# A change to a kernel

A Trainium2 kernel in raw Bass. Each change is traced through the code before it is run; then its result is given, and at the end why.

## The inputs

From the reference program:

~~~python
kernel_name = 'mk_xattn_ffn_d1_seqx_r8_934b3d'
~~~

The reference program's inputs, by name, type and shape:

~~~text
x: float32 [64, 64, 128]
ctx_1024: float32 [64, 64, 128]
L0_xattn_Wq: float32 [128, 128]
L0_xattn_bq: float32 [128]
L0_xattn_Wk: float32 [128, 128]
L0_xattn_bk: float32 [128]
L0_xattn_Wv: float32 [128, 128]
L0_xattn_bv: float32 [128]
L0_xattn_Wo: float32 [128, 128]
L0_xattn_bo: float32 [128]
L0_ffn_shared_w1: float32 [256, 128]
L0_ffn_shared_w2: float32 [128, 256]
L0_ffn_expert_w1: float32 [8, 256, 128]
L0_ffn_expert_w2: float32 [8, 128, 256]
L0_ffn_router_w: float32 [8, 128]
L0_ffn_ln_gamma: float32 [128]
L0_ffn_ln_beta: float32 [128]
~~~

## The kernel

This version passes the check below. Parts that the changes do not touch are left out, as marked.

~~~python
from contextlib import ExitStack
import concourse.bass as bass
from concourse import mybir
ALU = mybir.AluOpType
ACT = mybir.ActivationFunctionType
X = mybir.AxisListType.X
F32 = mybir.dt.float32
F16 = mybir.dt.float16
BF16 = mybir.dt.bfloat16
I32 = mybir.dt.int32
P = 128
D = 128
S = 64
HEADS, HD = 16, 8
QUADS = HEADS // 4
TILE = 128
CH = 256
NB = CH // S
EXPERTS = 8
FE = 256
BLOCKS = EXPERTS + 1
# ... lines 22 to 38 stand in the diff
    qk_dram = nc.dram_tensor("qk_terms", (SLOTS3, 2, 4, P, CH), F16).ap()
    by_expert = nc.dram_tensor("rows_by_expert", (EXPERTS * TOKENS, ROW), F32).ap()
    with ExitStack() as stack:
        def sb(name, shape, dt=F32):
            return stack.enter_context(nc.sbuf_tensor(name, shape, dt))
        def sem(name):
            return stack.enter_context(nc.semaphore(name))
        ident = sb("ident", [P, P])
# ... lines 47 to 49 left out
        woT = wts[:, 3 * P:4 * P]
        bo_row = wts[:, 4 * P:5 * P]
        rwT = wts[:, 5 * P:5 * P + EXPERTS]
        b_col = wts[:, 5 * P + 8:5 * P + 10]
        bv_col = wts[:, 5 * P + 10:5 * P + 11]
        ln_col = wts[:, 5 * P + 11:5 * P + 13]
# ... lines 56 to 58 left out
        w_sign = sb("w_sign", [P, WB, 2, FE], F16)
        w_over = sb("w_over", [P, 2, 2, FE], F16)
        w2_two = sb("w2_two", [P, 2, 2, D])
        ones = sb("ones", [P, P])
        thr1 = sb("thr1", [P, WB, FE])
        thr2 = sb("thr2", [P, WB, D])
# ... lines 65 to 71 stand in the diff
        x_res = sb("x_res", [P, 2, 2, D])
        stats = sb("stats", [P, 2, 6])
# ... lines 74 to 90 left out
        attn = sb("attn", [P, 2, 2, HEADS, HD])
        attnT = sb("attnT", [P, CH])
        stats2 = sb("stats2", [P, 2, 6])
        mv2 = sb("mv2", [P, 2, 2])
# ... lines 95 to 101 stand in the diff
        first = sb("first", [P, 2])
        onehot_b = sb("onehot_b", [P, 2, EXPERTS], BF16)
# ... lines 104 to 109 left out
        before = sb("before", [P, P], BF16)
# ... lines 111 to 116 left out
        part_no = sb("part_no", [P, 1])
        cnt = sb("cnt", [P, EXPERTS])
        over = sb("over", [P, EXPERTS, NT])
# ... lines 120 to 136 left out
        valid = sb("valid", [P, SLOTS])
        sl_ec = sb("sl_ec", [P, SLOTS])
        sl_base = sb("sl_base", [P, SLOTS])
        tab = sb("tab", [1, 2, SLOTS], I32)
        in_rows = sb("in_rows", [P, ROWBUFS, 2, ROW])
# ... lines 142 to 149 stand in the diff
        banks = [stack.enter_context(nc.psum_tensor(f"bank{i}", [P, 512], F32)) for i in range(8)]
        A = banks[0:2]
        ST = banks[2:4]
# ... lines 153 to 159 stand in the diff
        x_loaded = [sem(f"x_loaded{i}") for i in range(4)]
        c_loaded = [sem(f"c_loaded{i}") for i in range(4)]
# ... lines 162 to 164 left out
        region_cleared = sem("region_cleared")
        scattered = [sem("scattered0"), sem("scattered1")]
        rows_loaded = [sem("rows_loaded0"), sem("rows_loaded1")]
        rows_free = sem("rows_free")
        out_stored = [sem("out_stored0"), sem("out_stored1")]
# ... lines 170 to 179 left out
        weights_done = sem("weights_done")
# ... lines 181 to 190 left out
        max_done = [sem("max_done0"), sem("max_done1")]
# ... lines 192 to 194 left out
        e_done = [sem("e_done0"), sem("e_done1")]
        av_done = sem("av_done")
        rden_done = sem("rden_done")
        attn_done = sem("attn_done")
        attn_turned = sem("attn_turned")
        attnT_ready = sem("attnT_ready")
        y_done = sem("y_done")
        res_ready = sem("res_ready")
        x2_done = sem("x2_done")
# ... lines 204 to 207 left out
        hT_ready = sem("hT_ready")
        logits_done = sem("logits_done")
        shifted_done = sem("shifted_done")
# ... lines 211 to 213 left out
        dest_done = sem("dest_done")
# ... lines 215 to 219 left out
        st2_chain = sem("st2_chain")
# ... lines 221 to 226 stand in the diff
        o_chain = sem("o_chain")
# ... lines 228 to 233 left out
        f1_done = sem("f1_done")
# ... lines 235 to 241 stand in the diff
        def chunks(eng, body):
            for c in range(LATE):
                body(c, c % 2, c)
        def twos(c, r, shift):
            return (c + (shift + 2 - (r + shift) % 2)) * 8
# ... lines 247 to 250 left out
        def v_sums(hp):
# ... lines 252 to 259 stand in the diff
        def steps(eng, body):
            for u in range(4):
                body(u, u % ROWBUFS, u)
            with eng.Fori(4, STEPS - 4 - (ROWBUFS - 1), ROWBUFS) as u:
                for j in range(ROWBUFS):
# ... lines 265 to 269 left out
        def _(sp):
            def load_x(g):
                lo, hi = GROUPS[g]
                sp.dma_start(x_all[:, lo:hi].rearrange("p c t d -> p (c t d)"), x_in[:, lo * CH:hi * CH]).then_inc(x_loaded[g], 16)
            def load_c(g):
                lo, hi = GROUPS[g]
# ... lines 276 to 313 left out
            sp.wait_ge(k_zeroed, 1)
# ... lines 315 to 317 left out
            sp.wait_ge(k_zeroed, 2)
            load_terms(1)
            load_ffn_weights(1)
# ... lines 321 to 327 stand in the diff
                    load_c(3)
# ... lines 329 to 334 left out
                if has(k + 2):
                    if k == 0:
# ... lines 337 to 342 stand in the diff
            def body(u, m, k):
                if k >= 2:
                    sp.wait_ge(h_turned, u - 1)
                    carry_waits(sp)
                sp.wait_ge(rows_free, u + 1)
                carry_waits(sp)
# ... lines 349 to 355 stand in the diff
        def _(pool):
            n = [0]
            def then(ins):
                n[0] += 1
                ins.then_inc(pchain, 1)
                pool.wait_ge(pchain, n[0])
# ... lines 362 to 387 left out
            then(nc.gpsimd.memset(tri8[:], 1.0))
            nc.gpsimd.affine_select(out=tri8[:], in_=tri8[:], compare_op=ALU.is_ge, fill=0.0, base=0,
                                    pattern=[[1, EXPERTS], [-1, EXPERTS]], channel_multiplier=0)
# ... lines 391 to 397 stand in the diff
            x_scale(3, 1, 3)
            nc.gpsimd.memset(k_t[:, 2], 0.0).then_inc(k_zeroed, 1)
            pool.wait_ge(bo_ready, 1)
            def scale2(c, k):
# ... lines 402 to 404 left out
                nc.gpsimd.tensor_tensor(rstd2[:, :], w2var[:, :], minus_half[:, :], ALU.pow).then_inc(rstd2_done, 1)
            def add_seen(c, k):
# ... lines 407 to 409 left out
                nc.gpsimd.tensor_tensor(seen2[:, :], seen[:, :], onehot_b[:, 0, :], ALU.add).then_inc(seen_chain, 1)
# ... lines 411 to 416 stand in the diff
                if k >= 2:
                    pool.wait_ge(scattered[r], twos(c, r, -2) * 2)
                nc.gpsimd.iota(rows[:, r, :, TOKEN], pattern=[[TILE, 2]], base=c * CH, channel_multiplier=1,
                               allow_small_or_imprecise_dtypes=True).then_inc(token_done, 1)
            def scatter(c, r, k):
                pool.wait_ge(dest_done, c + 1)
                if k == 0:
                    pool.wait_ge(region_cleared, EXPERTS * 16)
# ... lines 425 to 427 left out
                for i in range(2):
                    nc.gpsimd.indirect_dma_start(by_expert, bass.IndirectOffsetOnAxis(ap=dest[:, r, i:i + 1], axis=0),
                                                 rows[:, r, i, :], None).then_inc(scattered[r], 16)
            def body(c, r, k):
                if has(k + 4):
                    x_scale(c + 4, r, k + 4)
                if has(k - 1):
                    if k >= 3:
                        pool.wait_ge(x2_done, c - 2)
                    nc.gpsimd.tensor_tensor(x_res[:, 1 - r], x_all[:, c - 1], b_row[:, :].unsqueeze(1).to_broadcast([P, 2, D]),
                                            ALU.add).then_inc(res_ready, 1)
                if has(k - 2):
                    add_seen(c - 2, k - 2)
# ... lines 441 to 446 stand in the diff
            def store_rows(u, m, k):
# ... lines 448 to 458 stand in the diff
        def _(pe):
            mm, tr = nc.tensor.matmul, nc.tensor.transpose
            def turn_x(c, r, k):
                pe.wait_ge(xn_ready, c + 1)
                if k >= 5:
                    pe.wait_ge(x2_done, c - 4)
                for i in range(2):
                    last = tr(M0[:, i * P:(i + 1) * P], xn[:, r, i, :], ident[:, :])
                last.then_inc(x_turned, 1)
            def proj_q(c, r):
                pe.wait_ge(xT_ready, c + 1)
                mm(M0[:, 0:CH], wT[:, 0, :], xT[:, r, :], start=True, stop=True).then_inc(q_proj, 1)
# ... lines 471 to 474 left out
            def proj_v(c, before_it):
                before_it()
                for b in range(NB):
                    src = c_t[:, c, b * S:(b + 1) * S]
                    for hp in range(2):
                        last = mm(M1[64 * hp:64 * hp + 64, b * 64:(b + 1) * 64], src, wT[:, 2, 64 * hp:64 * hp + 64], start=True, stop=True,
                                  skip_group_check=True)
# ... lines 482 to 499 left out
            def scores_st(T, i, hh):
# ... lines 501 to 504 left out
                for pr in range(4):
# ... lines 506 to 509 left out
                    for b in range(2):
                        t0 = i * TILE + b * S
                        last = mm(ST[hh][:, pr * 128 + b * S:pr * 128 + (b + 1) * S],
# ... lines 513 to 515 left out
            def attend(T, r, i):
                for hh in range(2):
                    pe.wait_ge(e_done[hh], T + 1)
                if T >= 1:
                    pe.wait_ge(attn_done, T)
                for pair in range(HEADS // 2):
                    for b in range(2):
                        last = mm(AV[64 * b:64 * b + 64, pair * 2 * VW:(pair + 1) * 2 * VW], e_t[:, i, pair // 4, pair % 4, b, :],
                                  v_t[:, r, 2 * i + b, pair].rearrange("p a b -> p (a b)"), start=True, stop=True,
                                  skip_group_check=True)
                last.then_inc(av_done, 1)
            def turn_attn(c, r, before_it):
                pe.wait_ge(attn_done, (c + 1) * 2)
# ... lines 529 to 541 stand in the diff
                before_it()
                for i in range(2):
                    last = tr(M1[:, i * P:(i + 1) * P], rows[:, r, i, 0:D], ident[:, :])
                last.then_inc(n2_turned, 1)
            def route(c, before_it):
# ... lines 547 to 553 stand in the diff
                pe.wait_ge(onehot_done, c + 1)
                if k >= 3:
                    pe.wait_ge(seen_done, c)
                before_it()
                mm(M2[:, 0:EXPERTS], before[:, :], onehot_b[:, 0, :], start=True, stop=False)
                mm(M2[:, 0:EXPERTS], ones_b[:, :], seen[:, :], start=False, stop=True)
                mm(M2[:, EXPERTS:2 * EXPERTS], before[:, :], onehot_b[:, 1, :], start=True, stop=False)
                mm(M2[:, EXPERTS:2 * EXPERTS], ones_b[:, :], onehot_b[:, 0, :], start=False, stop=False)
                mm(M2[:, EXPERTS:2 * EXPERTS], ones_b[:, :], seen[:, :], start=False, stop=True).then_inc(pos_done, 1)
            nothing = lambda: None
            def sums(e, bank):
                pe.wait_ge(w_abs_done, e + 1)
                mm(bank[:, 0:FE], ones[:, :], w_abs[:, e % WB, 0, :], start=True, stop=True, skip_group_check=True)
                for n in range(2):
                    mm(bank[:, FE:FE + D], ones[:, :], w_abs[:, e % WB, 1, n * D:(n + 1) * D], start=(n == 0), stop=(n == 1),
                       skip_group_check=True)
                for n in range(2):
# ... lines 571 to 576 stand in the diff
            pe.wait_ge(zeros_ready, 1)
            warm_up(4)
            pe.wait_ge(wts_loaded, 16)
            proj_k(0, 0, nothing)
# ... lines 581 to 585 left out
            mm(M2[:, 0:D], bv_col[:, 0:1].to_broadcast([P, P]), woT[:, :], start=True, stop=True).then_inc(bv_proj, 1)
# ... lines 587 to 600 left out
            pe.wait_ge(bo_ready, 1)
# ... lines 602 to 607 stand in the diff
                    turn_x(c + 3, 1 - r, k + 3)
                if has(k + 1):
                    proj_v(c + 1, lambda: pe.wait_ge(attnT_ready, c - 1) if has(k - 2)
# ... lines 611 to 651 left out
                if has(k - 1):
                    proj_o(c - 1, lambda: pe.wait_ge(q_lo_done, c + 4) if has(k + 3)
                           else pe.wait_ge(x2_done, c - 1))
# ... lines 655 to 657 left out
                if has(k + 1):
                    turn_negmax(c * 2 + 2, 0, lambda: pe.wait_ge(dest_done, c - 1) if has(k - 2)
                                else pe.wait_ge(negmaxT_ready, c * 2 + 2))
            chunks(pe, body)
# ... lines 662 to 668 stand in the diff
                r = m % 2
                pe.wait_ge(rows_loaded[m % 2], twos(u, m % 2, 0) * 2)
                if k >= 2:
                    pe.wait_ge(h32_done, u - 1)
                for i in range(2):
                    last = tr(XT[r][:, i * TILE:(i + 1) * TILE], in_rows[:, m, i, 0:D], ident[:, :])
                last.then_inc(h_turned, 1)
# ... lines 676 to 718 stand in the diff
        def _(act):
            fn = nc.scalar.activation
            def normalise(c, r, k):
# ... lines 722 to 724 left out
                for i in range(2):
                    last = fn(xn[:, r, i, :], x_all[:, c, i, :], ACT.Identity, bias=nmr[:, r, i:i + 1], scale=rstd[:, r, i:i + 1])
                last.then_inc(xn_ready, 1)
# ... lines 728 to 751 left out
            def keep_v(c, r, k):
# ... lines 753 to 755 left out
                for hp in range(2):
                    fn(v_part(r, hp), v_sums(hp), ACT.Copy).then_inc(v_done, 1)
            def keep_negmaxT(T, i, k):
                act.wait_ge(negmax_turned, T + 1)
                if k >= 1:
                    for hh in range(2):
                        act.wait_ge(st_done[hh], T - 1)
                fn(negmaxT[:, i, :], M2[:, :].bitcast(BF16)[:, 0:P], ACT.Copy).then_inc(negmaxT_ready, 1)
            def exponentials(T, i, k, hh):
                act.wait_ge(st_done[hh], T + 1)
                if k >= 2:
                    act.wait_ge(av_done, T - 1)
# ... lines 768 to 777 stand in the diff
            act.wait_ge(vconsts, 2)
# ... lines 779 to 794 left out
            def body(c, r, k):
# ... lines 796 to 799 left out
                if has(k + 3):
# ... lines 801 to 818 stand in the diff
                if k + 1 in LATER:
# ... lines 820 to 822 left out
                    exponentials(c * 2 + 1, 1, 2 * k + 1, 0)
# ... lines 824 to 845 stand in the diff
                r = m % 2
                experts = [act.value_load(tab[0:1, 1, bass.ds(u * 2 + i, 1)], min_val=0, max_val=EXPERTS - 1) for i in range(2)]
                if k + 1 < STEPS:
                    keep_h(u + 1, 1 - r, k + 1)
                silus(u, r, k, experts)
# ... lines 851 to 854 left out
        def _(dve):
            n = [0]
            v = nc.vector
            def then(ins):
                n[0] += 1
                ins.then_inc(chain, 1)
                dve.wait_ge(chain, n[0])
# ... lines 862 to 868 stand in the diff
                for r in range(2):
                    v.memset(v_part(r, hp, HD, VW), 1.0)
            v.engine_nop().then_inc(vconsts, 1)
            def x_moments(c, r, k):
                dve.wait_ge(x_loaded[group_of(k)], 16)
                for i in range(2):
                    v.bn_stats(stats[:, i, :], x_all[:, c, i, :]).then_inc(st_chain, 1)
# ... lines 876 to 898 left out
            def maxima(T, i, k, hh):
# ... lines 900 to 902 left out
                v.tensor_reduce(negmax[:, i, 8 * hh:8 * hh + 8], A[hh][:, :].rearrange("p (a b) -> p a b", b=S),
                                X, ALU.max, negate=True).then_inc(max_done[hh], 1)
            av = AV[:, 0:HEADS * VW].rearrange("p (h d) -> p h d", d=VW)
            def denominators(T):
                dve.wait_ge(av_done, T + 1)
                v.reciprocal(rden[:, :], av[:, :, HD]).then_inc(rden_done, 1)
            def divide(T, r, i):
                dve.wait_ge(rden_done, T + 1)
                v.tensor_tensor(attn[:, r, i], av[:, :, 0:HD], rden[:, :].unsqueeze(2).to_broadcast([P, HEADS, HD]),
                                ALU.mult).then_inc(attn_done, 1)
# ... lines 913 to 926 stand in the diff
                for i in range(2):
                    dve.wait_ge(st2_chain, c * 4 + 1 + i)
                    carry_waits(dve)
                    v.bn_aggr(mv2[:, i, :], stats2[:, i, :]).then_inc(st2_chain, 1)
# ... lines 931 to 940 stand in the diff
            def pick_top(c):
                dve.wait_ge(logits_done, c + 1)
                v.tensor_reduce(top[:, :], lg, X, ALU.max).then_inc(pick_chain, 1)
            def pick_shift(c, k):
                dve.wait_ge(pick_chain, c * 3 + 1)
                if k >= 1:
                    dve.wait_ge(expo_done, c)
                v.tensor_tensor(shifted[:], lg, wide(top[:, :]), ALU.subtract).then_inc(shifted_done, 1)
            def pick_rank(c):
                dve.wait_ge(shifted_done, c + 1)
                v.scalar_tensor_tensor(is_top[:], shifted[:], 0.0, rank8[:, :].unsqueeze(1).to_broadcast([P, 2, EXPERTS]),
                                       ALU.is_equal, ALU.mult).then_inc(pick_chain, 1)
            def pick_first(c):
                dve.wait_ge(pick_chain, c * 3 + 2)
                v.tensor_reduce(first[:, :], is_top[:], X, ALU.max).then_inc(pick_chain, 1)
            def pick_onehot(c, k):
                dve.wait_ge(pick_chain, c * 3 + 3)
                if k >= 1:
                    dve.wait_ge(seen_done, c)
                v.tensor_tensor(onehot_b[:], is_top[:], wide(first[:, :]), ALU.is_equal).then_inc(onehot_done, 1)
            def gate_sum(c):
                dve.wait_ge(expo_done, c + 1)
                v.tensor_reduce(expsum[:, :], expo[:], X, ALU.add).then_inc(gate_chain, 1)
            def gate(c, r):
                dve.wait_ge(gate_chain, c + 1)
                v.reciprocal(rows[:, r, :, GATE], expsum[:, :]).then_inc(row_done, 1)
            def place_pick(c):
                dve.wait_ge(pos_done, c + 1)
                v.tensor_tensor(pos8m[:], M2[:, 0:2 * EXPERTS].rearrange("p (a b) -> p a b", a=2), onehot_b[:],
                                ALU.mult).then_inc(place_chain, 1)
            def place_rows(c, r):
                dve.wait_ge(place_chain, c + 1)
                with nc.allow_low_precision(reason="whole numbers below 2 ** 24"):
                    v.tensor_reduce(dest[:, r, :], pos8m[:], X, ALU.add).then_inc(dest_done, 1)
# ... lines 975 to 1026 left out
            thresholds(1, ST[1])
            for half in range(2):
                maxima(0, 0, 0, half)
            thresholds(2, AV)
# ... lines 1031 to 1040 stand in the diff
                if has(k - 1):
                    denominators(c * 2 - 1)
                    if k - 1 >= 2:
                        dve.wait_ge(attn_turned, c - 2)
                    divide(c * 2 - 1, 1 - r, 1)
# ... lines 1046 to 1085 left out
            row8 = lambda a: a.unsqueeze(1).to_broadcast([P, SLOTS, EXPERTS])
            col8 = lambda a: a.unsqueeze(2).to_broadcast([P, SLOTS, EXPERTS])
            dve.wait_ge(counts_done, 1)
# ... lines 1089 to 1094 stand in the diff
            then(v.tensor_reduce(upto8[:, :], prod8[:], X, ALU.add))
            then(v.tensor_tensor(sl_ge[:], col8(slot_no[:, :]), row8(upto8[:, :]), ALU.is_ge))
            v.tensor_reduce(sl_e[:, :], sl_ge[:], X, ALU.add)
            v.tensor_tensor(sl_m[:], sl_ge[:], row8(tiles8[:, :]), ALU.mult)
            then(v.tensor_tensor(sl_m2[:], sl_ge[:], row8(next8[:, :]), ALU.mult))
# ... lines 1100 to 1109 left out
            then(v.tensor_tensor(sl_v2[:, :], sl_row[:, :], sl_n[:, :], ALU.is_lt))
            then(v.tensor_tensor(valid[:, :], sl_v1[:, :], sl_v2[:, :], ALU.mult))
            then(v.scalar_tensor_tensor(sl_base[:, :], sl_ec[:, :], float(TOKENS), sl_off[:, :], ALU.mult, ALU.add))
            then(v.tensor_copy(tab[0:1, 0, :], sl_base[0:1, :]))
            v.tensor_copy(tab[0:1, 1, :], sl_ec[0:1, :]).then_inc(tab_done, 1)
# ... lines 1115 to 1142 stand in the diff
                    split_h(u + 1, 1 - r, k + 1)
# ... lines 1144 to 1149 stand in the diff
WTS = 5 * P + 13
def kernel(**inputs):
    import numpy as np
    import concourse.bacc as bacc
    from concourse.bass_utils import run_bass_kernel_spmd
    nc = bacc.Bacc("TRN2", target_bir_lowering=False, num_devices=1)
    a = {name: np.asarray(value) for name, value in inputs.items()}
    shape = a["x"].shape
# ... lines 1158 to 1167 left out
    ffn = np.concatenate([np.concatenate([u.T, w.T.reshape(2, P, D).transpose(1, 0, 2).reshape(P, FE)], axis=1)
                          for u, w in zip(w1, w2)], axis=1)
    arrays = {"in_x": a["x"].reshape(-1, P, D).transpose(1, 0, 2).reshape(P, -1),
# ... lines 1171 to 1177 stand in the diff
~~~

## The check

Each version is built for the chip and then run in the instruction-level simulator with its race detector on. The run must end, and the outputs must be finite and agree with the reference within bounds. A version can fail by a data race, a semaphore race, a deadlock, NaN or inf, wrong values, a read of memory that it has not written, or a refusal by the build. The simulator fills memory that was never written with NaN and refuses most reads of bytes that still belong to an earlier tile.

## Change 1, to the kernel above

~~~diff
--- before.py
+++ after.py
@@ -22,17 +22,16 @@
 LN_EPS = 1e-5
 VW = HD + 1
 LNE = 4.1588830833596715
-ROW = 2 * D + 4
-GATE, TOKEN = 2 * D, 2 * D + 1
+ROW = D + 4
+GATE, TOKEN = D, D + 1
 def block_program(nc, x_in, ctx_in, wts_in, ffn_in, out):
-    TOKENS = out.shape[0]
+    TOKENS = out.shape[0] - P
     NCH = TOKENS // CH
     NT = TOKENS // TILE
     SLOTS = -(-((TOKENS + EXPERTS * (TILE - 1)) // TILE) // 8) * 8
     STEPS = SLOTS // 2
     ROWBUFS = 6
     assert (STEPS - 8) % ROWBUFS == 0
-    NOWHERE = float(2 * TOKENS)
     SCALE = float(HD) ** -0.5
     WB = 6
     SLOTS3 = 3
@@ -65,7 +64,7 @@
         s1 = sb("s1", [P, BLOCKS * 2])
         t1 = sb("t1", [P, BLOCKS, 2, P], F16)
         t2 = sb("t2", [P, BLOCKS, 2, D])
-        zeros = sb("zeros", [P, ROW])
+        zeros = sb("zeros", [P, 2 * D])
         lne = sb("lne", [P, 1])
         x_all = sb("x_all", [P, NCH, 2, D])
         c_t = sb("c_t", [P, NCH, CH])
@@ -95,7 +94,9 @@
         w2var = sb("w2var", [P, 2])
         rstd2 = sb("rstd2", [P, 2])
         rows = sb("rows", [P, 2, 2, ROW])
-        hT32 = sb("hT32", [P, CH])
+        hT32 = sb("hT32", [P, 2, CH])
+        g_s = sb("g_s", [P, 2, 2, CH])
+        nowhere = sb("nowhere", [P, 1])
         top = sb("top", [P, 2])
         shifted = sb("shifted", [P, 2, EXPERTS])
         is_top = sb("is_top", [P, 2, EXPERTS])
@@ -142,8 +143,7 @@
         h32 = sb("h32", [P, 2, CH])
         h_hi = sb("h_hi", [P, 2, CH], F16)
         h_lo = sb("h_lo", [P, 2, CH], F16)
-        g32 = sb("g32", [P, 2, 2, 2, CH])
-        o_part = sb("o_part", [P, 2, D])
+        g32 = sb("g32", [P, 2, 2, CH])
         o_rows = sb("o_rows", [P, 2, 2, D])
         o_idx_f = sb("o_idx_f", [P, 2])
         o_idx = sb("o_idx", [P, 2, 2], I32)
@@ -153,7 +153,9 @@
         AV = banks[4]
         M0, M1, M2 = banks[5:8]
         XT = (banks[0], banks[7])
-        F1 = ((banks[1], banks[2]), (banks[3], banks[4]))
+        F1 = (banks[1], banks[3])
+        SHARED_F = banks[0:2]
+        SHARED_Y = (banks[4], banks[5], banks[2], banks[3], banks[6])
         YY = (banks[5], banks[6])
         wts_loaded = sem("wts_loaded")
         ffn_w_loaded = [sem(f"ffn_w_loaded{i}") for i in range(3)]
@@ -221,6 +223,13 @@
         pick_chain = sem("pick_chain")
         gate_chain = sem("gate_chain")
         token_done = sem("token_done")
+        h_hi_kept = sem("h_hi_kept")
+        h_lo_kept = sem("h_lo_kept")
+        shared_f = sem("shared_f")
+        shared_g = sem("shared_g")
+        shared_y = sem("shared_y")
+        shared_added = sem("shared_added")
+        base_stored = sem("base_stored")
         seen_chain = sem("seen_chain")
         place_chain = sem("place_chain")
         h_chain = sem("h_chain")
@@ -235,7 +244,6 @@
         g32_done = sem("g32_done")
         f2_done = sem("f2_done")
         parts_done = sem("parts_done")
-        part_done = sem("part_done")
         o_done = sem("o_done")
         LATE = NCH + 2
         LATER = {k: e for k, e in zip((2, 4, 6, 8, 10, 12), range(3, BLOCKS))}
@@ -252,8 +260,14 @@
             return M1[64 * hp:64 * hp + 64, 0:CH].rearrange("p (x d) -> p x d", d=HD)
         def v_part(r, hp, lo=0, hi=HD):
             return v_t[64 * hp:64 * hp + 64, r].rearrange("p b pr hp d -> p hp (b pr) d")[:, hp, :, lo:hi]
+        def attn_bank(c):
+            return M1 if c < NCH - 1 else ST[0]
+        def y_bank(c):
+            return M0 if c < NCH - 1 else ST[1]
         def has(j):
             return 0 <= j < NCH
+        def h_terms(c):
+            return c_t[:, c].bitcast(F16).rearrange("p (l n) -> p l n", l=2)
         GROUPS = ((0, 1), (1, 4), (4, 8), (8, NCH))
         def group_of(k):
             return [g for g, (lo, hi) in enumerate(GROUPS) if lo <= k < hi][0]
@@ -321,7 +335,7 @@
             sp.wait_ge(vconsts, 1)
             def clear_regions():
                 for e in range(EXPERTS):
-                    sp.dma_start(by_expert[e * TOKENS:e * TOKENS + TILE], zeros[:, :]).then_inc(region_cleared, 16)
+                    sp.dma_start(by_expert[e * TOKENS:e * TOKENS + TILE], zeros[:, 0:ROW]).then_inc(region_cleared, 16)
             def body(c, r, k):
                 if k == 0:
                     load_x(3)
@@ -337,6 +351,10 @@
                         sp.wait_ge(k_zeroed, 3)
                     load_terms(c + 2)
             chunks(sp, body)
+            def store_base(lo, hi):
+                sp.wait_ge(shared_added, hi)
+                sp.dma_start(out[lo * CH:hi * CH].rearrange("(i p) d -> p i d", p=P),
+                             x_all[:, lo:hi].rearrange("p c i d -> p (c i) d")).then_inc(base_stored, 16)
             sp.wait_ge(tab_done, 1)
             sp.wait_ge(scattered[0], NCH * 16)
             sp.wait_ge(scattered[1], NCH * 16)
@@ -349,7 +367,12 @@
                 for i in range(2):
                     row = sp.value_load(tab[0:1, 0, bass.ds(u * 2 + i, 1)], min_val=0, max_val=EXPERTS * TOKENS - TILE)
                     sp.dma_start(in_rows[:, m, i, :], by_expert[bass.ds(row, TILE), :]).then_inc(rows_loaded[m % 2], 16)
+                if k == 1:
+                    store_base(0, 8)
+                if k == 3:
+                    store_base(8, NCH)
             steps(sp, body)
+            sp.wait_ge(base_stored, 2 * 16)
             for r in range(2):
                 sp.wait_ge(out_stored[r], STEPS * 16)
         @block.gpsimd
@@ -391,7 +414,7 @@
             iotas = ((rank8[:, :], [[-1, EXPERTS]], EXPERTS, 0), (region8[:, :], [[TOKENS, EXPERTS]], 0, 0),
                      (seen[:, :], [[TOKENS // P, EXPERTS]], 0, 0),
                      (thr[:], [[0, EXPERTS], [TILE, NT]], 0, 0), (slot_no[:, :], [[1, SLOTS]], 0, 0),
-                     (part_no[:, :], [[0, 1]], 0, 1))
+                     (part_no[:, :], [[0, 1]], 0, 1), (nowhere[:, :], [[0, 1]], TOKENS, 1))
             for o, pat, base, cm in iotas:
                 last = nc.gpsimd.iota(o, pattern=pat, base=base, channel_multiplier=cm, allow_small_or_imprecise_dtypes=True)
             last.then_inc(consts, 1)
@@ -411,6 +434,9 @@
                 pool.wait_ge(seen_chain, c + 1)
                 pool.wait_ge(pos_done, c + 1)
                 nc.gpsimd.tensor_tensor(seen[:, :], seen2[:, :], onehot_b[:, 1, :], ALU.add).then_inc(seen_done, 1)
+            def keep_lo(c, r):
+                pool.wait_ge(h_hi_kept, c + 1)
+                nc.gpsimd.tensor_tensor(h_terms(c)[:, 1], hT32[:, r, :], h_terms(c)[:, 0], ALU.subtract).then_inc(h_lo_kept, 1)
             def number_tokens(c, r, k):
                 if k == 0:
                     pool.wait_ge(vconsts, 2)
@@ -441,6 +467,7 @@
                 if has(k - 1):
                     scale2(c - 1, k - 1)
                 if has(k - 2):
+                    keep_lo(c - 2, r)
                     number_tokens(c - 2, r, k - 2)
                     scatter(c - 2, r, k - 2)
             chunks(pool, body)
@@ -448,11 +475,12 @@
                 r = m % 2
                 pool.wait_ge(o_done, u + 1)
                 pool.wait_ge(parts_done, u + 1)
+                if k == 0:
+                    pool.wait_ge(base_stored, 2 * 16)
                 pool.sem_inc(rows_free, 1)
                 for i in range(2):
                     nc.gpsimd.indirect_dma_start(out, bass.IndirectOffsetOnAxis(ap=o_idx[:, r, i:i + 1], axis=0),
-                                                 o_rows[:, r, i, :], None, bounds_check=TOKENS - 1,
-                                                 oob_is_err=False).then_inc(out_stored[r], 16)
+                                                 o_rows[:, r, i, :], None, compute_op=ALU.add).then_inc(out_stored[r], 16)
             pool.sem_inc(rows_free, ROWBUFS)
             steps(pool, store_rows)
         @block.tensor
@@ -529,13 +557,13 @@
                 before_it()
                 carry_waits(pe)
                 for i in range(2):
-                    last = tr(M1[:, i * P:(i + 1) * P], attn[:, r, i].rearrange("p a b -> p (a b)"), ident[:, :])
+                    last = tr(attn_bank(c)[:, i * P:(i + 1) * P], attn[:, r, i].rearrange("p a b -> p (a b)"), ident[:, :])
                 last.then_inc(attn_turned, 1)
             def proj_o(c, before_it):
                 pe.wait_ge(attnT_ready, c + 1)
                 before_it()
                 for i in range(2):
-                    last = mm(M0[:, i * P:(i + 1) * P], attnT[:, i * P:(i + 1) * P], woT[:, :], start=True, stop=True)
+                    last = mm(y_bank(c)[:, i * P:(i + 1) * P], attnT[:, i * P:(i + 1) * P], woT[:, :], start=True, stop=True)
                 last.then_inc(y_done, 1)
             def turn_n2(c, r, before_it):
                 pe.wait_ge(n2_done, (c + 1) * 2)
@@ -547,7 +575,7 @@
                 pe.wait_ge(hT_ready, c + 1)
                 before_it()
                 for i in range(2):
-                    last = mm(M2[:, i * EXPERTS:(i + 1) * EXPERTS], hT32[:, i * TILE:(i + 1) * TILE], rwT[:, :],
+                    last = mm(M2[:, i * EXPERTS:(i + 1) * EXPERTS], hT32[:, c % 2, i * TILE:(i + 1) * TILE], rwT[:, :],
                               start=True, stop=True)
                 last.then_inc(logits_done, 1)
             def count(c, k, before_it):
@@ -571,6 +599,28 @@
                     last = mm(bank[:, FE + D + n:FE + D + n + 1], w_abs[:, e % WB, 0, n * P:(n + 1) * P], ones[:, 0:1], start=True, stop=True,
                               skip_group_check=True)
                 last.then_inc(w_sums_done, 1)
+            def shared1(c):
+                pe.wait_ge(h_lo_kept, c + 1)
+                if c == 0:
+                    for hh in range(2):
+                        pe.wait_ge(max_done[hh], NT)
+                    pe.wait_ge(weights_done, 1)
+                if c >= 2:
+                    pe.wait_ge(shared_g, c - 1)
+                for f in range(2):
+                    for n in range(2):
+                        last = mm(SHARED_F[c % 2][:, f * CH:(f + 1) * CH], t1[:, 0, f, :], h_terms(c)[:, n], start=(n == 0), stop=(n == 1))
+                last.then_inc(shared_f, 1)
+            def shared2(c):
+                pe.wait_ge(shared_g, c + 1)
+                if c >= 10 and c % 2 == 0:
+                    pe.wait_ge(shared_added, c - 8)
+                o = SHARED_Y[c // 2 % 5]
+                for i in range(2):
+                    for f in range(2):
+                        last = mm(o[:, c % 2 * CH + i * D:c % 2 * CH + (i + 1) * D], g_s[:, c % 2, f, i * TILE:(i + 1) * TILE], t2[:, 0, f, :],
+                                  start=(f == 0), stop=(f == 1), skip_group_check=True)
+                last.then_inc(shared_y, 1)
             def warm_up(times):
                 for _ in range(times):
                     mm(M2[:, 0:256], zeros[:, 0:P], zeros[:, 0:256], start=True, stop=True)
@@ -602,6 +652,30 @@
             turn_negmax(0, 0, nothing)
             pe.wait_ge(thr_done, 2)
             def body(c, r, k):
+                if k == NCH:
+                    attend(c * 2 - 1, 1 - r, 1)
+                    turn_n2(c - 2, r, lambda: pe.wait_ge(attnT_ready, c - 1))
+                    shared1(0)
+                    for hh in range(2):
+                        pe.wait_ge(e_done[hh], NT)
+                    turn_attn(c - 1, 1 - r, nothing)
+                    route(c - 2, lambda: pe.wait_ge(dest_done, c - 2))
+                    proj_o(c - 1, nothing)
+                    count(c - 2, k, lambda: pe.wait_ge(shifted_done, c - 1))
+                    shared1(1)
+                    pe.wait_ge(attn_done, NT)
+                    shared2(0)
+                    return
+                if k == NCH + 1:
+                    turn_n2(c - 2, r, lambda: pe.wait_ge(hT_ready, c - 2))
+                    shared1(2)
+                    shared2(1)
+                    route(c - 2, lambda: pe.wait_ge(dest_done, c - 2))
+                    shared1(3)
+                    pe.wait_ge(x2_done, c - 2)
+                    shared2(2)
+                    count(c - 2, k, lambda: pe.wait_ge(shifted_done, c - 1))
+                    return
                 if has(k + 3):
                     if k < 2:
                         pe.wait_ge(q_lo_done, c + 3)
@@ -662,7 +736,11 @@
             pe.wait_ge(seen_done, NCH)
             pe.wait_ge(dest_done, NCH)
             mm(M2[:, 0:EXPERTS], ones_b[:, :], seen[:, :], start=True, stop=True).then_inc(counts_done, 1)
-            pe.wait_ge(attn_done, NT)
+            shared1(4)
+            for c in range(3, NCH):
+                shared2(c)
+                if c + 2 < NCH:
+                    shared1(c + 2)
             def experts_of(u):
                 return [pe.value_load(tab[0:1, 1, bass.ds(u * 2 + i, 1)], min_val=0, max_val=EXPERTS - 1) for i in range(2)]
             def turn_h(u, m, k):
@@ -676,43 +754,41 @@
             def layer1(u, r, k, experts):
                 pe.wait_ge(h_done, u + 1)
                 if k >= 2:
-                    pe.wait_ge(g32_done, u * 2 - 2)
-                for c in range(2):
-                    for n, h in enumerate((h_hi, h_lo)):
-                        last = mm(F1[r][0][:, c * CH:(c + 1) * CH], t1[:, 0, c, :], h[:, r, :], start=(n == 0), stop=(n == 1))
-                last.then_inc(f1_done, 1)
+                    pe.wait_ge(g32_done, u - 1)
                 for i, e in enumerate(experts):
                     for c in range(2):
                         for n, h in enumerate((h_hi, h_lo)):
-                            last = mm(F1[r][1][:, c * CH + i * TILE:c * CH + (i + 1) * TILE],
+                            last = mm(F1[r][:, c * CH + i * TILE:c * CH + (i + 1) * TILE],
                                       t1[:, bass.ds(e + 1, 1), c, :].rearrange("p a b -> p (a b)"),
                                       h[:, r, i * TILE:(i + 1) * TILE], start=(n == 0), stop=(n == 1))
                 last.then_inc(f1_done, 1)
             def layer2(u, r, k, experts):
                 if k >= 2:
                     pe.wait_ge(o_done, u - 1)
-                for w in range(2):
-                    pe.wait_ge(g32_done, u * 2 + 1 + w)
-                    for i, e in enumerate(experts):
-                        o = YY[r][:, (2 * w + i) * D:(2 * w + i + 1) * D]
-                        for c in range(2):
-                            wt = t2[:, 0, c, :] if w == 0 else t2[:, bass.ds(e + 1, 1), c, :].rearrange("p a b -> p (a b)")
-                            last = mm(o, g32[:, r, w, c, i * TILE:(i + 1) * TILE], wt, start=(c == 0), stop=(c == 1))
+                pe.wait_ge(g32_done, u + 1)
+                for i, e in enumerate(experts):
+                    for c in range(2):
+                        last = mm(YY[r][:, i * D:(i + 1) * D], g32[:, r, c, i * TILE:(i + 1) * TILE],
+                                  t2[:, bass.ds(e + 1, 1), c, :].rearrange("p a b -> p (a b)"), start=(c == 0), stop=(c == 1))
                 last.then_inc(f2_done, 1)
             def body(u, m, k):
                 r = m % 2
-                if k + 1 < STEPS:
-                    turn_h(u + 1, (m + 1) % ROWBUFS, k + 1)
                 if k in (4, STEPS - 4):
                     loaded[1 - r] = experts_of(u - 1)
                 loaded[r] = experts_of(u)
-                layer1(u, r, k, loaded[r])
+                if k == 0:
+                    layer1(u, r, k, loaded[r])
+                if k + 1 < STEPS:
+                    turn_h(u + 1, (m + 1) % ROWBUFS, k + 1)
                 if k >= 1:
+                    layer1(u, r, k, loaded[r])
                     layer2(u - 1, 1 - r, k - 1, loaded[1 - r])
             loaded = [None, None]
             pe.wait_ge(tab_done, 1)
+            pe.wait_ge(shared_g, NCH)
             turn_h(0, 0, 0)
             pe.wait_ge(weights_done, BLOCKS)
+            pe.wait_ge(shared_added, NCH)
             steps(pe, body)
             layer2(STEPS - 1, 1, STEPS - 1, loaded[1])
         @block.scalar
@@ -768,10 +844,23 @@
                 fn(e_t[:, i, hh].rearrange("p a b c -> p (a b c)"), ST[hh][:, :], ACT.Exp, bias=lne_col, scale=SCALE).then_inc(e_done[hh], 1)
             def keep_attnT(c):
                 act.wait_ge(attn_turned, c + 1)
-                fn(attnT[:, :], M1[:, 0:CH], ACT.Copy).then_inc(attnT_ready, 1)
-            def keep_hT(c):
+                fn(attnT[:, :], attn_bank(c)[:, 0:CH], ACT.Copy).then_inc(attnT_ready, 1)
+            def keep_hT(c, r, k):
                 act.wait_ge(n2_turned, c + 1)
-                fn(hT32[:, :], M1[:, 0:CH], ACT.Identity, bias=ln_col[:, 1:2], scale=ln_col[:, 0:1]).then_inc(hT_ready, 1)
+                if k >= 2:
+                    act.wait_ge(logits_done, c - 1)
+                    act.wait_ge(h_lo_kept, c - 1)
+                fn(hT32[:, r, :], M1[:, 0:CH], ACT.Identity, bias=ln_col[:, 1:2], scale=ln_col[:, 0:1]).then_inc(hT_ready, 1)
+            def keep_hi(c, r):
+                act.wait_ge(hT_ready, c + 1)
+                fn(h_terms(c)[:, 0], hT32[:, r, :], ACT.Copy).then_inc(h_hi_kept, 1)
+            def shared_silu(c):
+                act.wait_ge(shared_f, c + 1)
+                if c >= 2:
+                    act.wait_ge(shared_y, c - 1)
+                for f in range(2):
+                    last = fn(g_s[:, c % 2, f, :], SHARED_F[c % 2][:, f * CH:(f + 1) * CH], ACT.Silu, scale=s1[:, f:f + 1])
+                last.then_inc(shared_g, 1)
             lne_col = lne[:, 0:1]
             act.wait_ge(zeros_ready, 1)
             fn(in_rows[:, 0, 0, 0:1], zeros[:, 0:1], ACT.Identity)
@@ -801,18 +890,28 @@
                     q_hi(c + 3, 1 - r, k + 3)
                 if has(k):
                     exponentials(c * 2, 0, 2 * k, 1)
-                if has(k - 2):
-                    keep_hT(c - 2)
+                if has(k - 2) and k <= NCH:
+                    keep_hT(c - 2, r, k - 2)
                 if has(k):
                     exponentials(c * 2, 0, 2 * k, 0)
                 if has(k + 3):
                     k_hi(c + 3, 1 - r, k + 3)
+                if k == NCH:
+                    keep_attnT(c - 1)
+                if k == NCH + 1:
+                    shared_silu(0)
+                    shared_silu(1)
+                    keep_hT(c - 2, r, k - 2)
+                if has(k - 2):
+                    keep_hi(c - 2, r)
+                if k == NCH + 1:
+                    shared_silu(2)
                 if has(k - 2):
                     act.wait_ge(shifted_done, c - 1)
                     fn(expo[:], shifted[:], ACT.Exp).then_inc(expo_done, 1)
                 if has(k):
                     keep_negmaxT(c * 2 + 1, 1, k)
-                if has(k - 1):
+                if has(k - 1) and k < NCH:
                     keep_attnT(c - 1)
                 if has(k + 4):
                     normalise(c + 4, r, k + 4)
@@ -824,22 +923,20 @@
                 if has(k + 1):
                     keep_negmaxT(c * 2 + 2, 0, k + 1)
             chunks(act, body)
+            for c in range(3, NCH):
+                shared_silu(c)
             def keep_h(u, r, k):
                 act.wait_ge(h_turned, u + 1)
                 if k >= 2:
                     act.wait_ge(h_done, u - 1)
                 fn(h32[:, r, :], XT[r][:, 0:CH], ACT.Identity, bias=ln_col[:, 1:2], scale=ln_col[:, 0:1]).then_inc(h32_done, 1)
             def silus(u, r, k, experts):
-                act.wait_ge(f1_done, u * 2 + 1)
+                act.wait_ge(f1_done, u + 1)
                 if k >= 2:
                     act.wait_ge(f2_done, u - 1)
-                for c in range(2):
-                    last = fn(g32[:, r, 0, c, :], F1[r][0][:, c * CH:(c + 1) * CH], ACT.Silu, scale=s1[:, c:c + 1])
-                last.then_inc(g32_done, 1)
-                act.wait_ge(f1_done, u * 2 + 2)
                 for i, e in enumerate(experts):
                     for c in range(2):
-                        last = fn(g32[:, r, 1, c, i * TILE:(i + 1) * TILE], F1[r][1][:, c * CH + i * TILE:c * CH + (i + 1) * TILE],
+                        last = fn(g32[:, r, c, i * TILE:(i + 1) * TILE], F1[r][:, c * CH + i * TILE:c * CH + (i + 1) * TILE],
                                   ACT.Silu, scale=s1[:, bass.ds(e * 2 + (2 + c), 1)])
                 last.then_inc(g32_done, 1)
             def body(u, m, k):
@@ -862,7 +959,7 @@
             v.memset(zeros[:, :], 0.0).then_inc(zeros_ready, 1)
             v.engine_nop().then_inc(vconsts, 1)
             v.memset(lne[:, :], LNE)
-            v.memset(rows[:, :, :, 2 * D:ROW], 0.0)
+            v.memset(rows[:, :, :, D:ROW], 0.0)
             v.memset(negmax[:], 0.0)
             then(v.memset(v_t[:], 0.0))
             for hp in range(2):
@@ -913,14 +1010,12 @@
             def residual(c, r, k):
                 dve.wait_ge(y_done, c + 1)
                 dve.wait_ge(res_ready, c + 1)
-                if k >= 2:
-                    dve.wait_ge(scattered[r], twos(c, r, -2) * 2)
-                v.tensor_tensor(rows[:, r, :, D:2 * D], M0[:, 0:CH].rearrange("p (a b) -> p a b", a=2), x_res[:, r],
+                v.tensor_tensor(x_all[:, c], y_bank(c)[:, 0:CH].rearrange("p (a b) -> p a b", a=2), x_res[:, r],
                                 ALU.add).then_inc(x2_done, 1)
             def moments2(c, r):
                 dve.wait_ge(x2_done, c + 1)
                 for i in range(2):
-                    v.bn_stats(stats2[:, i, :], rows[:, r, i, D:2 * D]).then_inc(st2_chain, 1)
+                    v.bn_stats(stats2[:, i, :], x_all[:, c, i, :]).then_inc(st2_chain, 1)
             def aggregate2(c, k):
                 if k >= 1:
                     dve.wait_ge(rstd2_done, c)
@@ -931,10 +1026,12 @@
             def variance2(c):
                 dve.wait_ge(st2_chain, c * 4 + 4)
                 v.tensor_scalar(w2var[:, :], mv2[:, :, 1], 1.0 + LN_EPS, LN_EPS * LN_EPS, ALU.mult, ALU.add).then_inc(stats2_done, 1)
-            def normalise2(c, r):
+            def normalise2(c, r, k):
                 dve.wait_ge(rstd2_done, c + 1)
-                for i in range(2):
-                    v.tensor_scalar(rows[:, r, i, 0:D], rows[:, r, i, D:2 * D], mv2[:, i, 0:1], rstd2[:, i:i + 1],
+                if k >= 2:
+                    dve.wait_ge(scattered[r], twos(c, r, -2) * 2)
+                for i in range(2):
+                    v.tensor_scalar(rows[:, r, i, 0:D], x_all[:, c, i, :], mv2[:, i, 0:1], rstd2[:, i:i + 1],
                                     ALU.subtract, ALU.mult).then_inc(n2_done, 1)
             lg = M2[:, 0:2 * EXPERTS].rearrange("p (a b) -> p a b", a=2)
             wide = lambda a: a.unsqueeze(2).to_broadcast([P, 2, EXPERTS])
@@ -1031,10 +1128,39 @@
             quantised = {0: (1,), 1: (2,)}
             quantised.update({k + 1: (e,) for k, e in LATER.items()})
             def body(c, r, k):
+                if k == NCH:
+                    normalise2(c - 2, r, k - 2)
+                    denominators(c * 2 - 1)
+                    dve.wait_ge(attn_turned, c - 2)
+                    divide(c * 2 - 1, 1 - r, 1)
+                    pick_top(c - 2)
+                    pick_shift(c - 2, k - 2)
+                    pick_rank(c - 2)
+                    pick_first(c - 2)
+                    pick_onehot(c - 2, k - 2)
+                    residual(c - 1, 1 - r, k - 1)
+                    moments2(c - 1, 1 - r)
+                    aggregate2(c - 1, k - 1)
+                    variance2(c - 1)
+                    gate_sum(c - 2)
+                    gate(c - 2, r)
+                    place_pick(c - 2)
+                    place_rows(c - 2, r)
+                    return
+                if k == NCH + 1:
+                    normalise2(c - 2, r, k - 2)
+                    pick_top(c - 2)
+                    pick_shift(c - 2, k - 2)
+                    pick_rank(c - 2)
+                    pick_first(c - 2)
+                    pick_onehot(c - 2, k - 2)
+                    place_pick(c - 2)
+                    place_rows(c - 2, r)
+                    return
                 if has(k + 4):
                     x_moments(c + 4, r, k + 4)
                 if has(k - 2):
-                    normalise2(c - 2, r)
+                    normalise2(c - 2, r, k - 2)
                 if has(k + 4):
                     x_aggregate(c + 4, r, k + 4)
                     x_eps(c + 4, r)
@@ -1089,6 +1215,8 @@
             then(v.tensor_tensor(cnt[:, :], M2[:, 0:EXPERTS], region8[:, :], ALU.subtract))
             then(v.tensor_tensor(over[:], cnt[:, :].unsqueeze(2).to_broadcast([P, EXPERTS, NT]), thr[:], ALU.is_gt))
             then(v.tensor_reduce(tiles8[:, :], over[:], X, ALU.add))
+            gate_sum(NCH - 1)
+            gate(NCH - 1, (NCH - 1) % 2)
             then(v.tensor_tensor(prod8[:], tiles8[:, :].unsqueeze(1).to_broadcast([P, EXPERTS, EXPERTS]), tri8[:], ALU.mult))
             v.tensor_tensor(next8[:, 0:EXPERTS - 1], cnt[:, 1:EXPERTS], cnt[:, 0:EXPERTS - 1], ALU.subtract)
             v.tensor_scalar(next8[:, EXPERTS - 1:EXPERTS], cnt[:, EXPERTS - 1:EXPERTS], -1.0, None, ALU.mult)
@@ -1115,28 +1243,26 @@
             def split_h(u, r, k):
                 dve.wait_ge(h32_done, u + 1)
                 if k >= 2:
-                    dve.wait_ge(f1_done, u * 2 - 2)
+                    dve.wait_ge(f1_done, u - 1)
                 v.tensor_copy(h_hi[:, r, :], h32[:, r, :]).then_inc(h_chain, 1)
                 dve.wait_ge(h_chain, u + 1)
                 v.tensor_tensor(h_lo[:, r, :], h32[:, r, :], h_hi[:, r, :], ALU.subtract).then_inc(h_done, 1)
+            def shared_add(lo):
+                dve.wait_ge(shared_y, lo + 2)
+                v.tensor_tensor(x_all[:, lo:lo + 2].rearrange("p c i d -> p (c i d)"), SHARED_Y[lo // 2 % 5][:, :],
+                                x_all[:, lo:lo + 2].rearrange("p c i d -> p (c i d)"), ALU.add).then_inc(shared_added, 2)
             def finish_rows(u, m, k):
                 r = m % 2
                 dve.wait_ge(f2_done, u + 1)
                 dve.wait_ge(rows_loaded[m % 2], twos(u, m % 2, 0) * 2)
-                if k >= 1:
-                    dve.wait_ge(parts_done, u)
-                for i in range(2):
-                    v.scalar_tensor_tensor(o_part[:, i, :], YY[r][:, (2 + i) * D:(3 + i) * D], in_rows[:, m, i, GATE:GATE + 1],
-                                           in_rows[:, m, i, D:2 * D], ALU.mult, ALU.add).then_inc(part_done, 1)
-                v.scalar_tensor_tensor(o_idx_f[:, :], in_rows[:, m, :, TOKEN], -NOWHERE, valid[:, bass.ds(u * 2, 2)],
-                                       ALU.add, ALU.mult).then_inc(o_chain, 1)
-                dve.wait_ge(part_done, u * 2 + 2)
                 if k >= 2:
                     dve.wait_ge(out_stored[r], twos(u, r, -2) * 2)
-                v.tensor_tensor(o_rows[:, r], YY[r][:, 0:2 * D].rearrange("p (a b) -> p a b", a=2), o_part[:],
-                                ALU.add).then_inc(o_done, 1)
+                v.tensor_tensor(o_rows[:, r], YY[r][:, 0:2 * D].rearrange("p (a b) -> p a b", a=2),
+                                in_rows[:, m, :, GATE].unsqueeze(2).to_broadcast([P, 2, D]), ALU.mult).then_inc(o_done, 1)
+                v.scalar_tensor_tensor(o_idx_f[:, :], in_rows[:, m, :, TOKEN], nowhere[:, 0:1], valid[:, bass.ds(u * 2, 2)],
+                                       ALU.subtract, ALU.mult).then_inc(o_chain, 1)
                 dve.wait_ge(o_chain, u + 1)
-                v.tensor_scalar(o_idx[:, r, :], o_idx_f[:, :], NOWHERE, None, ALU.add).then_inc(parts_done, 1)
+                v.tensor_scalar(o_idx[:, r, :], o_idx_f[:, :], nowhere[:, 0:1], None, ALU.add).then_inc(parts_done, 1)
             def body(u, m, k):
                 r = m % 2
                 if k + 1 < STEPS:
@@ -1144,6 +1270,8 @@
                 if k >= 1:
                     finish_rows(u - 1, (m + ROWBUFS - 1) % ROWBUFS, k - 1)
             dve.wait_ge(tab_done, 1)
+            for lo in range(0, NCH, 2):
+                shared_add(lo)
             split_h(0, 0, 0)
             steps(dve, body)
             finish_rows(STEPS - 1, (STEPS - 1) % ROWBUFS, STEPS - 1)
@@ -1171,7 +1299,7 @@
               "in_ctx": a["ctx_1024"].reshape(-1, D).T, "in_wts": wts, "in_ffn": ffn}
     arrays = {name: np.ascontiguousarray(value) for name, value in arrays.items()}
     args = [nc.dram_tensor(name, value.shape, mybir.dt.from_np(value.dtype), kind="ExternalInput").ap() for name, value in arrays.items()]
-    args.append(nc.dram_tensor("out", (shape[0] * shape[1], shape[2]), F32, kind="ExternalOutput").ap())
+    args.append(nc.dram_tensor("out", (shape[0] * shape[1] + P, shape[2]), F32, kind="ExternalOutput").ap())
     block_program(nc, *args)
     r = run_bass_kernel_spmd(nc, [arrays], core_ids=[0])
-    return r.results[0]["out"].reshape(shape)
+    return r.results[0]["out"][:shape[0] * shape[1]].reshape(shape)
~~~

### Trace

1. Hunks in order.
- `ROW` shrinks to 132, `GATE`=128, `TOKEN`=129; `TOKENS = out.shape[0] - P`; `NOWHERE` goes.
- `zeros` is [P,256]; `hT32` gains two slots; `g_s`, `nowhere` are new; `g32` halves; `o_part` goes.
- `F1` = banks 1, 3; `SHARED_F` = banks 0, 1; `SHARED_Y` = banks 4, 5, 2, 3, 6; seven new semaphores; `part_done` goes.
- `attn_bank`, `y_bank` move the last chunk to `ST[0]`, `ST[1]`; `h_terms(c)` views `c_t[:, c]` as F16.
- SP: `zeros[:, 0:ROW]`; `store_base` stores `x_all` to `out`.
- Pool: iota of `nowhere`, `keep_lo`, accumulating scatter after `base_stored`.
- PE: `shared1`, `shared2`, bodies for k = NCH and NCH+1, tail loop, shorter `layer1`/`layer2`, reordered step body.
- ACT: `keep_hT` slots, `keep_hi`, `shared_silu`, shorter `silus`.
- DVE: residual into `x_all`, wait moved to `normalise2`, special bodies, last gate deferred, `shared_add`, new `finish_rows`.
- Host: `out` gains P rows.

2. Sizes. `LATER` quantises at k up to 13 and `store_base(8, NCH)` needs NCH > 8. `(STEPS - 8) % 6 == 0` holds for NCH = 16: TOKENS 4096, (4096+1016)//128 = 39, SLOTS 40, STEPS 20. NCH = 16 and NT = 32 are used below. SBUF grows by 1 KiB (`hT32`) plus 4 KiB (`g_s`) and loses 4 KiB (`g32`), 1 KiB (`o_part`) and 8 KiB in `rows` and `in_rows`, so it shrinks.

3. PE tail. Inside the chunks, k = 16 issues `shared1(0)`, `shared1(1)`, `shared2(0)`; k = 17 issues `shared1(2)`, `shared2(1)`, `shared1(3)`, `shared2(2)`. After the chunks come `shared1(4)` and then `for c in range(3, NCH): shared2(c)` with `if c + 2 < NCH: shared1(c + 2)`. c = 3 gives `shared1(5)`, c = 13 gives `shared1(15)`. Each index 0..15 occurs once for both functions, so `shared_f` and `shared_y` reach 16.

4. Does k = 16, 17 lock? PE `shared2(0)` waits `shared_g >= 1`. ACT gives it in `shared_silu(0)` at the head of its k = 17. Before that, ACT at k = 16 needs `n2_turned >= 15`, `attn_turned >= 16` and `shifted_done >= 15`. PE issues `turn_n2(14)`, `turn_attn(15)` and `route(14)` ahead of `shared2(0)`. `turn_attn(15)` needs `attn_done >= 32`, from DVE `divide(31)`, which follows `attend(31)` and `attn_turned >= 14`. `count(14)` needs `onehot_done >= 15`, issued by DVE before `residual(15)`. `shared_silu(1)` needs `shared_f >= 2`, issued before `shared2(0)`. At k = 17, `turn_n2(15)` needs Pool `scale2(15)`, which sits in Pool's k = 16 ahead of `keep_lo(14)`. `shared1(2)` waits `shared_g >= 1`. `shared1(3)` waits `shared_g >= 2`. `shared2(2)` waits `shared_g >= 3`: ACT reaches `shared_silu(2)` after `keep_hT(15)` and `keep_hi(15)`, with `shared_y >= 1` and `shared_f >= 3` already issued, and before it waits `shifted_done >= 16`. No cycle forms here.

5. Later waits. `shared2(10)` waits `shared_added >= 2`. DVE runs `shared_add(0)` after `tab_done`, which needs `counts_done`, issued before the tail. The deferred `gate_sum(15)` needs `expo_done >= 16` from ACT's k = 17; Pool's `scatter(15)` waits are left out (425 to 427), and DVE's table code shows no wait on `scattered`. c = 12 waits 4 and c = 14 waits 6, increments of 2 from adds 2 and 4, which need `shared_y` 4 and 6. All are reachable.

6. Bank reuse, tail of attention.
- Banks 0, 1: `shared1(0)` waits `max_done[hh] >= 32`, the last `maxima`; reuse waits `shared_g >= c - 1`.
- Bank 2, 3: `turn_attn(15)` follows `e_done[hh] >= 32`. `keep_attnT(15)` is covered by `proj_o`'s `attnT_ready >= 16`.
- Bank 4: `attn_done >= NT` precedes `shared2(0)`.
- Bank 5: `shared2(2)` follows `x2_done >= 15`, which is `residual(14)`, the last M0 reader since chunk 15 uses bank 3.
- Bank 3 at c = 6: `residual(15)` precedes `normalise2(15)` on DVE, whose `n2_done` PE waited in `turn_n2(15)`; `normalise2` sits behind `dve.wait_ge(x2_done, 16)` in `moments2`.
- Bank 6 at c = 8: `route(15)` waited `hT_ready >= 16`.
- M1 for `turn_n2(14)`: `attnT_ready >= 15` covers `keep_attnT(14)`.
- `shared_add(0)` waits `shared_y >= 2`, so both halves of bank 4 are finished; PE returns there only at c = 10.
Each `start=True` group finishes before the next opens in that bank, so the clearing of written-bits that the Trainium skill (PSUM — Partial Sum Buffer) describes leaves finished data intact.

7. `h_terms`. 256 fp32 give 2 × 256 F16. `keep_hi(c)` overwrites `c_t[:, c]` at k = c+2, after `hT_ready >= c + 1`, which descends from `turn_n2(c)`; `proj_v(c)` ran at k = c−1, earlier on PE, where matmuls complete in program order per the Trainium skill (TensorE: Matmul & The Clock Gate). `proj_k`'s lines are left out. `keep_lo` waits `h_hi_kept`, touches SBUF only, and `keep_hT(c)` waits `h_lo_kept >= c - 1` and `logits_done >= c - 1` before reusing the slot. `keep_lo(c-2)` comes after `keep_hi(c-2)`, which precedes it without need of later Pool work.

8. `x_all[:, c]` written by `residual(c)`. Pool's read into `x_res` is covered by `res_ready >= c + 1`; ACT's `normalise(c)` is upstream of `y_done`. `shared_add` follows `normalise2` through many `chain` waits. `store_base(0, 8)` waits `shared_added >= 8`, the second waits 16.

9. `rows[:, r]`. The `scattered` wait moves with the first write into `normalise2`. c = 2, r = 0: `twos` = (2 + 0 − 0)·8 = 16, doubled 32, both DMAs of scatter 0. c = 15, r = 1: (15 − 1)·8·2 = 224, seven scatters of slot 1. The deferred `gate(15)` comes after that wait.

10. Expert steps. PE waits `shared_g >= 16` before `turn_h(0)` writes bank 0 and `shared_added >= 16` before banks 3, 5, 6. `counts_done`'s M2 read ends before `tab_done`, which precedes `turn_h(1)` on bank 7. One `f1_done` and one `g32_done` per step match `u + 1` and `u - 1`. The removed `dve.wait_ge(parts_done, u)` guarded `o_idx_f`: the write of step u follows the read of step u−1 on DVE. For u ≥ 2 the `out_stored` wait covers only step u−2. Between them lies `split_h(u+1)`, whose `dve.wait_ge(h_chain, ...)` waits on a later DVE instruction; the queue is in order. For the last two calls, u = 18 and 19, no `split_h` lies between, only the `o_rows` write. That is a same-engine write after read, one instruction apart.

11. Accumulating scatter. Invalid rows get (tok − nowhere)·0 + nowhere = 4096 + p, unique within one DMA and in range of 4224 rows. Both DMAs `i = 0, 1` of a step can hit those rows with no wait between them, and rows 4096..4223 are never written by `store_base`, which covers 0..4095. The accumulate reads its destination, and the Trainium skill (DMA: Bandwidth & Descriptors) says concurrent accumulates to the same bytes lose writes. With 40 slots and 32 tiles of tokens, trailing slots are wholly invalid, so the overlap is certain. The host slices these rows off, so valid outputs are untouched; each valid token occurs once, after `base_stored >= 32`. Whether the detector follows indirect destinations by index, or flags a read of unwritten `out` rows, the Trainium skill does not say; both DMAs named the whole of `out` before the change too.

12. Weighing. No deadlock and no bank conflict appeared. The open points, in order: accumulation onto unwritten, discarded rows 4096+p (NaN or a race report), then the dropped `parts_done` wait. Both rest on checker behaviour rather than a line that corrupts kept output. The riskiest access is the accumulating store, closed for real rows by `pool.wait_ge(base_stored, 2 * 16)` and for dummy rows by the host slice. A pass is the likelier result.

Verdict before the run: it passes the check (chance of passing: 57 in 100).

### Result

The version failed with a data race.

~~~text
RaceCondition: Single-core race (core 0)
READ(out) without proper synchronization with prior op WRITE(out) that updates out_stored1 to 48, but this READ only waited on out_stored1 >= 32. Both are SDMA packets (numbered per (queue, engine) ring, over the whole run, in the order their producers registered them): prior is packet #38 on SWDGE queue 0 (qPoolDynamic) engine 0; current is packet #40 on SWDGE queue 0 (qPoolDynamic) engine 0: same ring (engine 0), but no packet from #38 up to (not including) #40 carries DMB, and a bit on the later packet itself orders nothing before it. Remedy: DMB on the earlier packet (or one between them)  [cut]
Prior Instruction I-1472 :  PL DMACopy out=[dt.float32@out_set:[[128, 4224], [1, 128]]] in=[dt.float32@o_rows_set+256:[[512, 128], [1, 128]], dt.int32@o_idx_set+2:[[4, 128], [1, 1]], R[Pool_last_index_1470]] queue=qPoolDynamic mode=Copy oob_is_err=True cce_op=AluOpType.add single_packet=False ant_dge_precooked=False  update:S[out_stored1]+=16
Current Instruction I-1488 :  PL DMACopy out=[dt.float32@out_set:[[128, 4224], [1, 128]]] in=[dt.float32@o_rows_set:[[512, 128], [1, 128]], dt.int32@o_idx_set:[[4, 128], [1, 1]], R[Pool_last_index_1486]] queue=qPoolDynamic mode=Copy oob_is_err=True cce_op=AluOpType.add single_packet=False ant_dge_precooked=False  update:S[out_stored0]+=16
~~~

## Trying a fix

Step 11 found it. I-1472 is step 3, i = 0 (`out_stored1` 32 to 48); I-1488 is step 4, which inherited only >= 32. Both accumulate into 4096+p. A repair needs separate dummy rows for the four DMAs of two steps. Step 10's dropped `parts_done` wait returns.

~~~diff
--- before.py
+++ after.py
@@ -26,5 +26,5 @@
 GATE, TOKEN = D, D + 1
 def block_program(nc, x_in, ctx_in, wts_in, ffn_in, out):
-    TOKENS = out.shape[0] - P
+    TOKENS = out.shape[0] - 4 * P
     NCH = TOKENS // CH
     NT = TOKENS // TILE
@@ -97,5 +97,5 @@
         hT32 = sb("hT32", [P, 2, CH])
         g_s = sb("g_s", [P, 2, 2, CH])
-        nowhere = sb("nowhere", [P, 1])
+        nowhere = sb("nowhere", [P, 4])
         top = sb("top", [P, 2])
         shifted = sb("shifted", [P, 2, EXPERTS])
@@ -415,5 +415,5 @@
                      (seen[:, :], [[TOKENS // P, EXPERTS]], 0, 0),
                      (thr[:], [[0, EXPERTS], [TILE, NT]], 0, 0), (slot_no[:, :], [[1, SLOTS]], 0, 0),
-                     (part_no[:, :], [[0, 1]], 0, 1), (nowhere[:, :], [[0, 1]], TOKENS, 1))
+                     (part_no[:, :], [[0, 1]], 0, 1), (nowhere[:, :], [[P, 4]], TOKENS, 1))
             for o, pat, base, cm in iotas:
                 last = nc.gpsimd.iota(o, pattern=pat, base=base, channel_multiplier=cm, allow_small_or_imprecise_dtypes=True)
@@ -1260,8 +1260,15 @@
                 v.tensor_tensor(o_rows[:, r], YY[r][:, 0:2 * D].rearrange("p (a b) -> p a b", a=2),
                                 in_rows[:, m, :, GATE].unsqueeze(2).to_broadcast([P, 2, D]), ALU.mult).then_inc(o_done, 1)
-                v.scalar_tensor_tensor(o_idx_f[:, :], in_rows[:, m, :, TOKEN], nowhere[:, 0:1], valid[:, bass.ds(u * 2, 2)],
-                                       ALU.subtract, ALU.mult).then_inc(o_chain, 1)
+                if k >= 1:
+                    dve.wait_ge(parts_done, u)
+                for i in range(2):
+                    last = v.scalar_tensor_tensor(o_idx_f[:, i:i + 1], in_rows[:, m, i, TOKEN:TOKEN + 1],
+                                                  nowhere[:, 2 * r + i:2 * r + i + 1], valid[:, bass.ds(u * 2 + i, 1)],
+                                                  ALU.subtract, ALU.mult)
+                last.then_inc(o_chain, 1)
                 dve.wait_ge(o_chain, u + 1)
-                v.tensor_scalar(o_idx[:, r, :], o_idx_f[:, :], nowhere[:, 0:1], None, ALU.add).then_inc(parts_done, 1)
+                for i in range(2):
+                    last = v.tensor_scalar(o_idx[:, r, i:i + 1], o_idx_f[:, i:i + 1], nowhere[:, 2 * r + i:2 * r + i + 1], None, ALU.add)
+                last.then_inc(parts_done, 1)
             def body(u, m, k):
                 r = m % 2
@@ -1300,5 +1307,5 @@
     arrays = {name: np.ascontiguousarray(value) for name, value in arrays.items()}
     args = [nc.dram_tensor(name, value.shape, mybir.dt.from_np(value.dtype), kind="ExternalInput").ap() for name, value in arrays.items()]
-    args.append(nc.dram_tensor("out", (shape[0] * shape[1] + P, shape[2]), F32, kind="ExternalOutput").ap())
+    args.append(nc.dram_tensor("out", (shape[0] * shape[1] + 4 * P, shape[2]), F32, kind="ExternalOutput").ap())
     block_program(nc, *args)
     r = run_bass_kernel_spmd(nc, [arrays], core_ids=[0])
~~~

Each pair (r, i) owns 128 dummy rows, and their next use two steps later follows the `out_stored[r]` wait for both DMAs. Real rows keep one addend. Counts of `o_chain` and `parts_done` stay one per step, and `nowhere` grows by only 12 bytes per partition. The returned wait names an earlier step, so it cannot lock. The remaining risks are the accumulate reading unwritten dummy rows and a fault that the race hid in later steps. Chance of passing: 77 in 100.

The patched version passed the check.

The run confirms that separate dummy rows for the four DMAs of two neighbouring steps cure the fault for the check (the patched version was not run on a chip). Neighbouring DMAs stay unordered and the accumulating scatter stays; `out` grows by 384 more rows. Separate rows were one repair, not a need: waiting for the earlier DMA's full completion count before issuing the next would order the accumulates as well. The returned `parts_done` wait was not tested alone, so its need is unproven. The first accumulate into each dummy row still lands on memory that was never written.

## Why change 1 failed

The rule is in the message and in the Trainium skill (DMA: Bandwidth & Descriptors): sharing a ring does not order a later DMA's read after an earlier DMA's write; the author's means is the completion semaphore, or rows that differ. In the original kernel `bounds_check=TOKENS - 1, oob_is_err=False` dropped invalid rows, so no dummy row was touched. On a chip only dummy rows could lose writes, and the host slices them off.

On a chip. Only the checker objects to this; by the code and the pages no harm to the result on a chip follows (not run).

The trace in hindsight. Step 11 found the overlap and called it "certain". Step 12 then closed it "for dummy rows by the host slice". The slice protects values, but the check fails unordered accesses to the same DRAM rows when one of them writes, kept or not.

Step 11 also leaned on "both DMAs named the whole of `out` before the change too", as a sign that the detector might stay silent. The diff shows that `bounds_check` had dropped invalid rows then and that the change removes it, so rows past the tokens are written and read for the first time.

It examined only the pair i = 0, 1 of one step. Running `twos(u, r, -2) * 2` for u = 3, 4 shows that neighbouring steps are unordered too.

Two corrections. At most 39 slots are used, so only slot 39 is surely wholly invalid; the overlap is still certain, since slot 38 is either unused too or the partly filled last tile of an expert. In step 10, the call before `finish_rows(u)` is `split_h(u + 2)`, not `split_h(u+1)`.

To carry over. When a scatter stops dropping invalid rows and sends them to dummy rows, check whether two DMAs that no completion semaphore orders, within a step or across neighbouring steps, can address the same dummy row. Discarding those rows on the host does not remove the race from the check.
